# A change to a kernel

A Trainium2 kernel in raw Bass for eight cores. Each change is traced through the code before it is run; then its result is given, and at the end why.

## The inputs

From the reference program:

~~~python
kernel_name = 'mk_xattn_seq_d4_seqx_r4_b9c2e9'
~~~

The reference program's inputs, by name, type and shape, before any split over the cores:

~~~text
x: float32 [8, 256, 256]
ctx_768: float32 [8, 77, 192]
mask_BxS2_if1: int32 [8, 77]
L0_xattn_ln1_g: float32 [256]
L0_xattn_ln1_b: float32 [256]
L0_xattn_ln2_g: float32 [256]
L0_xattn_ln2_b: float32 [256]
L0_xattn_ln3_g: float32 [256]
L0_xattn_ln3_b: float32 [256]
L0_xattn_sa_wq: float32 [256, 1024]
L0_xattn_sa_wk: float32 [256, 1024]
L0_xattn_sa_wv: float32 [256, 1024]
L0_xattn_sa_wo: float32 [1024, 256]
L0_xattn_sa_bo: float32 [256]
L0_xattn_ca_wq: float32 [256, 1024]
L0_xattn_ca_wk: float32 [192, 1024]
L0_xattn_ca_wv: float32 [192, 1024]
L0_xattn_ca_wo: float32 [1024, 256]
L0_xattn_ca_bo: float32 [256]
L0_xattn_ff_w1: float32 [256, 2048]
L0_xattn_ff_b1: float32 [2048]
L0_xattn_ff_w2: float32 [1024, 256]
L0_xattn_ff_b2: float32 [256]
L1_xattn_wq1: float32 [1024, 256]
L1_xattn_wk1: float32 [1024, 256]
L1_xattn_wv1: float32 [1024, 256]
L1_xattn_wo1: float32 [256, 1024]
L1_xattn_bo1: float32 [256]
L1_xattn_wq2: float32 [1024, 256]
L1_xattn_wk2: float32 [1024, 192]
L1_xattn_wv2: float32 [1024, 192]
L1_xattn_wo2: float32 [256, 1024]
L1_xattn_bo2: float32 [256]
L1_xattn_w_geglu: float32 [2048, 256]
L1_xattn_b_geglu: float32 [2048]
L1_xattn_w_ffout: float32 [256, 1024]
L1_xattn_b_ffout: float32 [256]
L1_xattn_ln1_g: float32 [256]
L1_xattn_ln1_b: float32 [256]
L1_xattn_ln2_g: float32 [256]
L1_xattn_ln2_b: float32 [256]
L1_xattn_ln3_g: float32 [256]
L1_xattn_ln3_b: float32 [256]
L2_xattn_Wq: float32 [256, 2048]
L2_xattn_Wk: float32 [192, 2048]
L2_xattn_Wv: float32 [192, 2048]
L2_xattn_Wo: float32 [2048, 256]
L2_xattn_gamma: float32 [256]
L2_xattn_beta: float32 [256]
L3_xattn_ln1_g: float32 [256]
L3_xattn_ln1_b: float32 [256]
L3_xattn_ln2_g: float32 [256]
L3_xattn_ln2_b: float32 [256]
L3_xattn_ln3_g: float32 [256]
L3_xattn_ln3_b: float32 [256]
L3_xattn_Wq1: float32 [256, 1024]
L3_xattn_Wk1: float32 [256, 1024]
L3_xattn_Wv1: float32 [256, 1024]
L3_xattn_Wo1: float32 [1024, 256]
L3_xattn_bo1: float32 [256]
L3_xattn_Wq2: float32 [256, 1024]
L3_xattn_Wk2: float32 [192, 1024]
L3_xattn_Wv2: float32 [192, 1024]
L3_xattn_Wo2: float32 [1024, 256]
L3_xattn_bo2: float32 [256]
L3_xattn_Wff1: float32 [256, 2048]
L3_xattn_bff1: float32 [2048]
L3_xattn_Wff2: float32 [1024, 256]
L3_xattn_bff2: float32 [256]
~~~

## The kernel

This version passes the check below. Parts that the changes do not touch are left out, as marked.

~~~python
import numpy as np
import concourse.bass as bass
from concourse import mybir
F32 = mybir.dt.float32
F32R = mybir.dt.float32r
I32 = mybir.dt.int32
ALU = mybir.AluOpType
ACT = mybir.ActivationFunctionType
AX = mybir.AxisListType
P = 128
NCORES = 8
SEQ, DM = 256, 256
NKEY, DCTX = 77, 192
KEYP = NKEY + 1
HEADS, DH = 16, 64
DATT = HEADS * DH
SCALE = DH ** -0.5
PAIRS = HEADS // 2
DFF = 4 * DM
FFT = DFF // P
MHEADS, MDH = 8, 256
MPAIRS = MHEADS // 2
MSCALE = MDH ** -0.5
# ... lines 24 to 29 stand in the diff
NWHOLE = 6
EPS = 1e-5
MASKED = 2.0 ** 127
BLOCKS = 3
PHASES = [("self", 0), ("cross", 0), ("ff", 0), ("self", 1), ("cross", 1), ("ff", 1), ("masked", 0),
          ("self", 2), ("cross", 2), ("ff", 2)]
MASKED_PHASE = 6
WARM_PRODUCTS = 5
IDLE_PRODUCTS = {8: 17, 9: 17}
EARLY_CONTEXT = MASKED_PHASE + 2
FOLD_AFTER = {1: 0, 2: 1, 4: 2, 5: 3}
FOLD_NAMES = ("MK", "MQ", "MV", "MO")
CHUNKS_OF = {
    "self": ["QK0", "V0", "QK1", "V1", "O0", "QK2", "QK3", "O1"],
    "cross": ["Q0", "O0", "Q1", "O1"],
    "ff": ["GA0", "GA1", "D0", "GA2", "GA3", "D1"],
    "masked": [],
}
CONTEXT = ["K0", "V0", "K1", "V1"]
SPLIT_NAMES = [(_g, _n) for _g, (_kind, _) in enumerate(PHASES) for _n in CHUNKS_OF[_kind]]
WHOLE_NAMES = []
for _g in (1, 2, 4, 5):
    if PHASES[_g][0] == "cross":
        WHOLE_NAMES += [(_g, _n) for _n in CONTEXT]
    WHOLE_NAMES += [(_g, f"{FOLD_NAMES[FOLD_AFTER[_g]]}{_u}") for _u in range(MPAIRS)]
WHOLE_NAMES += [(EARLY_CONTEXT, _n) for _n in CONTEXT]
WHOLE_AFTER = {11: 1, 12: 1, 13: 1, 14: 1, 15: 1, 16: 1, 20: 1, 22: 2, 23: 1, 25: 1, 26: 3, 31: 4, 39: 3, 40: 1, 44: 3, 48: 3}
STREAM = []
for _n, _name in enumerate(SPLIT_NAMES):
    STREAM.append(_name)
    _done = sum(WHOLE_AFTER[_k] for _k in WHOLE_AFTER if _k < _n)
    STREAM += WHOLE_NAMES[_done:_done + WHOLE_AFTER.get(_n, 0)]
INDEX = {key: i for i, key in enumerate(STREAM)}
NCHUNKS = len(STREAM)
WHOLE = [INDEX[key] for key in WHOLE_NAMES]
SPLIT = [INDEX[key] for key in SPLIT_NAMES]
NTH = {i: n for part in (WHOLE, SPLIT) for n, i in enumerate(part)}
BY_VECTOR = SPLIT[0:3]
BY_POOL = SPLIT[3:]
BY_SCALAR = SPLIT[0:5]
# ... lines 70 to 77 stand in the diff
        return nc.alloc_sbuf_tensor(name, shape, dtype)
    def ps(name):
        return nc.alloc_psum_tensor(name, [P, 512], F32)
    X = sb("X", [P, JT, DM])
    W = sb("W", [P, NSLOT, 2, CHUNK], F32R)
    stage = sb("stage", [P, NSTAGE, CHUNK])
    ident = sb("ident", [P, P])
    lnT = sb("lnT", [P, 2, BLOCKS * 3, KT])
    ffb = sb("ffb", [P, BLOCKS, 2 * FFT])
    bias = sb("bias", [P, 2, DM])
    mln = sb("mln", [P, 2, DM])
    halves = sb("halves", [P, JT])
    bnst = sb("bnst", [P, JT, 9])
    mv = sb("mv", [P, JT, 2])
    rstd = sb("rstd", [P, JT])
    xhat = sb("xhat", [P, JT, DM])
    xT = xhat[:, :, :].rearrange("p j d -> p (j d)").rearrange("p (k t) -> p k t", k=KT)
    hTh, hTl = sb("hTh", [P, KT, SEQ], F32R), sb("hTl", [P, KT, SEQ], F32R)
    kT = sb("kT", [P, PAIRS, 2, KEYP])
    foldT, mkT = sb("foldT", [P, 2 * MHEADS, KEYP]), sb("mkT", [P, 2 * MHEADS, KEYP])
    W32 = sb("W32", [P, NWHOLE, CHUNK])
    qkh, qkl = sb("qkh", [P, 2, 512], F32R), sb("qkl", [P, 2, 512], F32R)
    qkT = sb("qkT", [P, 2, 512])
    V = sb("V", [P, JT, HEADS, DH])
    mv_ = V[0:KEYP, :, :, :].rearrange("p j i d -> p (j i d)")
    Vc = sb("Vc", [NKEY, HEADS, DH])
    prob = sb("prob", [P, 2, 512])
    negmax = sb("negmax", [P, 2, 4])
# ... lines 106 to 114 stand in the diff
    bankS = [ps("S0"), ps("S1")]
    bankT = [ps("T0"), ps("T1")]
    bankQ, bankO, bankM, bankA = ps("Q"), ps("O_ps"), ps("M"), ps("A")
    accum = bankA[:, :].rearrange("p (j d) -> p j d", j=JT)
    def down_sum(g, j):
        return bankO[:, 0:DM] if g == len(PHASES) - 1 and j == 1 else accum[:, j, :]
    scorebank = [bankS[0], bankS[1], bankQ, bankO]
    headbank = [bankS[0], bankS[1], bankM]
    foldbank = {"cross": [bankS[0], bankT[0], bankS[0], bankS[1]], "ff": [bankO, bankQ, bankS[0], bankA],
                "last": [bankO, bankQ, bankT[0], bankA]}
    valuebank = [bankT[0], bankT[1], bankO, bankA]
    gatebank, upbank = [bankT[0], bankT[1], bankQ], [bankS[0], bankS[1], bankM]
    maskedbank = [bankM, bankT[1]]
    keybank = [bankQ, bankO]
    qkbank = [bankQ, bankM]
    x_loaded = [sem("x_loaded0"), sem("x_loaded1")]
    ln_loaded, ctx_loaded, ffb_loaded, mask_loaded, mln_loaded = [
        sem(n) for n in ("ln_loaded", "ctx_loaded", "ffb_loaded", "mask_loaded", "mln_loaded")]
    consts_made, mask_ready, warm_made = sem("consts_made"), sem("mask_ready"), sem("warm_made")
    keys_zeroed, eps_made = sem("keys_zeroed"), sem("eps_made")
    stage_loaded = [sem(f"stage_loaded{i}") for i in range(NSTAGE)]
    scalar_high, vector_split, pool_split = sem("scalar_high"), sem("vector_split"), sem("pool_split")
    pool_high = sem("pool_high")
    bias_loaded = [sem("bias_loaded0"), sem("bias_loaded1")]
    ctx_padded = sem("ctx_padded")
    whole_loaded = [sem(f"whole_loaded{i}") for i in range(NWHOLE)]
    xT_by_act, xT_by_dve = sem("xT_by_act"), sem("xT_by_dve")
    stored = sem("stored")
    x_done, xb_done = sem("x_done"), sem("xb_done")
    bn_ready, ln_stats, rstd_ready = sem("bn_ready"), sem("ln_stats"), sem("rstd_ready")
    xhat_centred, xhat_by_act = sem("xhat_centred"), sem("xhat_by_act")
    xhat_ready, xT_ready, hT_ready = sem("xhat_ready"), sem("xT_ready"), sem("hT_ready")
    hTh_by_act, hTh_by_dve, hT32_by_act, hT32_by_dve = (
        sem("hTh_by_act"), sem("hTh_by_dve"), sem("hT32_by_act"), sem("hT32_by_dve"))
    fold_ready, fold_done = sem("fold_ready"), sem("fold_done")
    S = {}
    for kind, names in {
        "self": "qk_ready qk_high qk_split v_ready v_by_act v_by_dve s_ready max_ready exp_done sum_inv p_norm "
                "pT_ready pT_by_act pT_by_dve o_ready o_high o_split o_step",
        "cross": "k_ready k_copied v_ready v_copied q_ready q_copied s_ready "
                 "max_ready exp_done sum_inv p_norm pT_ready pT_copied o_ready o_high o_split o_step",
        "ff": "a_ready g_ready gelu_done f_ready f_high f_split f_step",
        "masked": "s_ready max_ready exp_done sum_inv p_norm pT_ready pT_copied o_step r_ready y_ready",
    }.items():
        S[kind] = {n: sem(f"{kind}_{n}") for n in names.split()}
    went_on = {nc.gpsimd.engine: sem("pool_went_on"), nc.vector.engine: sem("dve_went_on")}
    def after(eng, semaphore, count):
        if count > 0:
            eng.wait_ge(semaphore, count)
    def hold(eng, semaphore, count):
        eng.wait_ge(semaphore, count)
# ... lines 166 to 168 left out
    def released(i):
        g, name = STREAM[i]
# ... lines 171 to 174 left out
        if kind == "self":
            return {"Q": (s["qk_ready"], PAIRS * blk + 2 * n + 2), "V": (s["v_ready"], 4 * blk + 2 * n + 2),
                    "O": (s["o_step"], PAIRS * blk + 4 * n + 4)}[name[0]]
        if kind == "cross":
            return {"Q": (s["q_ready"], PAIRS * blk + 4 * n + 4), "K": (s["k_ready"], 2 * blk + n + 1),
                    "V": (s["v_ready"], 2 * blk + n + 1), "O": (s["o_step"], PAIRS * blk + 4 * n + 4)}[name[0]]
# ... lines 181 to 183 left out
    def high(i):
        return W[0:rows_of(i), NTH[i] % NSLOT, 0, :]
    def low(i):
        return W[0:rows_of(i), NTH[i] % NSLOT, 1, :]
    def staged(i):
        return stage[0:rows_of(i), NTH[i] % NSTAGE, :]
    def stage_arrival(i):
        return stage_loaded[NTH[i] % NSTAGE], 16 * (NTH[i] // NSTAGE + 1)
    def whole(i):
        return W32[0:rows_of(i), NTH[i] % NWHOLE, :]
    def arrive(pe, g, name):
        i = INDEX[g, name]
        if i in WHOLE:
            pe.wait_ge(whole_loaded[NTH[i] % NWHOLE], 16 * (NTH[i] // NWHOLE + 1))
        else:
            pe.wait_ge(*split_of(i))
    def w_tile(g, name, lo, n):
        i = INDEX[g, name]
        return high(i)[:, lo:lo + n], low(i)[:, lo:lo + n]
    def whole_tile(g, name, lo, n):
        return whole(INDEX[g, name])[:, lo:lo + n]
# ... lines 205 to 208 left out
    def product_early(pe, terms, late, high_there, low_there, starts=(0,), between=lambda: None):
        low_passes = []
        for n, (o, lhs, rhs, _) in enumerate(terms):
            if n < len(high_there):
                pe.wait_ge(*high_there[n])
            nc.tensor.matmul(o, lhs[0], rhs[0], start=(n in starts), stop=False, skip_group_check=True)
            nc.tensor.matmul(o, *((lhs[1], rhs[0]) if late else (lhs[0], rhs[1])), start=False, stop=False,
                             skip_group_check=True)
        between()
        for n, (o, lhs, rhs, last) in enumerate(terms):
            if n < len(low_there):
                pe.wait_ge(*low_there[n])
            low_passes.append(nc.tensor.matmul(o, *((lhs[0], rhs[1]) if late else (lhs[1], rhs[0])), start=False,
                                               stop=last, skip_group_check=True))
# ... lines 223 to 229 left out
    def turnbank(g):
        return {"self": (bankM, bankS[1]), "cross": (bankT[0], bankT[1]), "ff": (bankM, bankQ),
# ... lines 232 to 248 left out
    def weigh_pair(pe, s, p, bank, heads, keys, values, there, at=0):
        for k, v in enumerate(values):
            for hh in range(2):
                if k == 0 and hh < len(there):
                    pe.wait_ge(*there[hh])
                m = nc.tensor.matmul(bank[hh * DH:(hh + 1) * DH, at:at + SEQ], v[:, 2 * p + hh, :],
                                     probT[0:keys, heads[hh][0], heads[hh][1] + k * SEQ:heads[hh][1] + (k + 1) * SEQ],
                                     start=(k == 0), stop=(k == len(values) - 1), skip_group_check=True)
# ... lines 257 to 267 left out
    def pe_self(pe, g):
        s, r = S["self"], PHASES[g][1]
        def qk(p):
# ... lines 271 to 274 left out
            if p == 0:
                after(pe, fold_done, folded_before(g) - 1)
                if g + 1 == EARLY_CONTEXT:
                    pe.wait_ge(S["cross"]["k_copied"], 2 * r + 1)
# ... lines 279 to 281 left out
            if p == 0 and g == 0:
                for n, (q, h) in enumerate(((0, 0), (0, 1), (1, 0))):
                    for k in range(KT):
                        for half in range(2):
# ... lines 286 to 292 left out
                            m = nc.tensor.matmul(o, lhs[q], rhs[h], start=(n == 0 and k == 0 and half == 0),
                                                 stop=(n == 2 and k == KT - 1), skip_group_check=True)
# ... lines 295 to 298 left out
        def values(n):
            half, j = n // 2, n % 2
            if n == 0 and g + 1 == EARLY_CONTEXT:
                pe.wait_ge(S["cross"]["v_copied"], 2 * r + 1)
            if n == 0 and g == 0:
                pe.wait_ge(scalar_high, 2 * BY_SCALAR.index(INDEX[g, "V0"]) + 2)
                w = [w_tile(g, "V0", k * 512, 512) for k in range(KT)]
                for m, (h, q) in enumerate(((0, 0), (1, 0), (0, 1))):
                    for j in range(JT):
                        for k in range(KT):
                            if m == 2 and j == 0 and k == 0:
                                arrive(pe, g, "V0")
                            v = nc.tensor.matmul(valuebank[j][:, :], hT_tokens(j)[k][h], w[k][q], start=(m == 0 and k == 0),
                                                 stop=(m == 2 and k == KT - 1), skip_group_check=True)
# ... lines 313 to 317 left out
            if j == 0:
                arrive(pe, g, f"V{half}")
            if n == 2 and g + 1 == EARLY_CONTEXT:
                pe.wait_ge(S["cross"]["k_copied"], 2 * r + 2)
            if n == 3:
                after(pe, fold_done, folded_before(g))
            for k in range(KT):
                m = product(valuebank[n][:, :], hT_tokens(j)[k], w_tile(g, f"V{half}", k * 512, 512),
                            start=(k == 0), stop=(k == KT - 1))
            m.then_inc(s["v_ready"], 1)
        def scores(p):
            pe.wait_ge(s["qk_high"], PAIRS * r + p + 1)
            if p == 0:
                after(pe, fold_done, folded_before(g))
                if g + 1 == EARLY_CONTEXT:
                    pe.wait_ge(S["cross"]["v_copied"], 2 * r + 2)
# ... lines 334 to 337 left out
            for n, (q, k) in enumerate(((qkh, qkh), (qkl, qkh), (qkh, qkl))):
                if n == 1:
                    pe.wait_ge(s["qk_split"], PAIRS * r + p + 1)
                for j in range(JT):
                    for hh, i in enumerate(halves_):
                        m = nc.tensor.matmul(headbank[(2 * p + hh) % 3][:, j * SEQ:(j + 1) * SEQ],
                                             q[i, u, j * P:(j + 1) * P], k[i, u, SEQ:2 * SEQ],
                                             start=(n == 0 and j == 0), stop=(n == 2), skip_group_check=True)
# ... lines 346 to 349 left out
                pe.wait_ge(s[("v_by_act", "v_by_dve")[h]], 2 * r + 1)
            else:
                pe.wait_ge(s[("pT_by_act", "pT_by_dve")[h % 2]], PAIRS * r + h // 2)
            for k in range(JT):
                for j in range(JT):
                    t = nc.tensor.transpose(bankT[h % 2][:, k * SEQ + j * P:k * SEQ + (j + 1) * P],
                                            prob[:, h % 2, j * SEQ + k * P:j * SEQ + (k + 1) * P],
                                            ident[:, :])
            t.then_inc(s["pT_ready"], 1)
        def weigh(p):
            after(pe, s["o_split"], PAIRS * r + p)
            if p == 0:
                pe.wait_ge(s["v_by_act"], 2 * r + 2)
                pe.wait_ge(s["v_by_dve"], 2 * r + 2)
            there = [(s[n], PAIRS * r + p + 1) for n in ("pT_by_act", "pT_by_dve")]
            weigh_pair(pe, s, p, bankO, [(0, 0), (1, 0)], P, [V[:, j, :, :] for j in range(JT)], there)
        qk(0)
        values(0)
        values(1)
        scores(0)
        qk(1)
        values(2)
        values(3)
        for p in range(PAIRS):
            if p + 1 < PAIRS:
                scores(p + 1)
            turn(2 * p)
            if p == PAIRS - 1:
                o_project(pe, s, g, r, PAIRS - 3)
            turn(2 * p + 1)
            if p + 2 < PAIRS:
                qk(p + 2)
            elif p + 2 == PAIRS and g + 1 != EARLY_CONTEXT:
                cross_keys(pe, g + 1, 0)
            if p >= 1 and p < PAIRS - 3 or p == PAIRS - 1:
                o_project(pe, s, g, r, p - 1)
            elif p == (PAIRS - 2 if g + 1 == EARLY_CONTEXT else PAIRS - 3):
                o_project(pe, s, g, r, PAIRS - 4)
            weigh(p)
        if g + 1 != EARLY_CONTEXT:
            cross_values(pe, g + 1, 0, (0,))
        o_project(pe, s, g, r, PAIRS - 1)
        if g + 1 != EARLY_CONTEXT:
            cross_values(pe, g + 1, 0, (1, 2, 3))
            cross_keys(pe, g + 1, 1)
        if g + 1 in FOLD_AFTER:
            fold_unit(pe, g + 1, 0, (0,))
        pe_turn_x(pe, g + 1)
        if g + 1 in FOLD_AFTER:
            fold_unit(pe, g + 1, 0, (1,))
    def cross_keys(pe, g, half):
# ... lines 401 to 414 stand in the diff
        return (bankS[1], bankA)[half]
    def cross_values(pe, g, half, quarters=range(4)):
        s, r = S["cross"], PHASES[g][1]
        if 0 in quarters:
            arrive(pe, g, f"V{half}")
        for q in quarters:
            n, c = q // CT * SEQ, q % CT
            m = nc.tensor.matmul(cross_valuebank(g, half)[0:NKEY, n:n + SEQ], ctx[:, c, 0:NKEY],
                                 whole_tile(g, f"V{half}", c * 512 + n, SEQ), start=(c == 0), stop=(c == CT - 1))
        if 3 in quarters:
            m.then_inc(s["v_ready"], 1)
    def pe_cross(pe, g):
        s, r = S["cross"], PHASES[g][1]
        def query(p):
            if p % 4 == 0:
                arrive(pe, g, f"Q{p // 4}")
            after(pe, s["q_copied"], PAIRS * r + p - 1)
            terms = [(query_bank(p), w_tile(g, f"Q{p // 4}", k * 512 + (p % 4) * P, P), hT[k], k == KT - 1)
                     for k in range(KT)]
            product_early(pe, terms, 1, (), ())[-1].then_inc(s["q_ready"], 1)
        def first_queries():
            arrive(pe, g, "Q0")
            after(pe, s["q_copied"], PAIRS * r)
            terms = [(query_bank(p), w_tile(g, "Q0", k * 512 + p * P, P), hT[k], k == KT - 1)
                     for p in range(2) for k in range(KT)]
            low = product_early(pe, terms, 1, *hT_there(g), starts=(0, KT))
            for p in range(2):
                low[KT * p + KT - 1].then_inc(s["q_ready"], 1)
        def scores(p):
            if p in (0, PAIRS // 2):
                pe.wait_ge(s["k_copied"], 2 * r + 1 + p // (PAIRS // 2))
            if p >= 2:
                pe.wait_ge(s["p_norm"], PAIRS * r + p - 1)
            if p == 0 and g in FOLD_AFTER:
                pe.wait_ge(fold_done, folded_before(g) + 1)
            if p == 1:
                pe.wait_ge(s["v_copied"], 2 * r + 1)
            u = p % 2
            pe.wait_ge(s["q_copied"], PAIRS * r + p + 1)
            for j in range(JT):
                m = nc.tensor.matmul(bankS[u][:, j * 2 * KEYP:(j + 1) * 2 * KEYP], qkT[:, u, j * P:(j + 1) * P],
                                     kT[:, p, :, :].rearrange("p e c -> p (e c)"), start=True, stop=True)
            m.then_inc(s["s_ready"], 1)
        def turn(p):
            pe.wait_ge(s["p_norm"], PAIRS * r + p + 1)
            if p >= 2:
                pe.wait_ge(s["pT_copied"], PAIRS * r + p - 1)
            turn_quad(p % 2, bankT[p % 2]).then_inc(s["pT_ready"], 1)
        def weigh(p):
            after(pe, s["o_split"], PAIRS * r + p - p % 2)
            if p == 0:
                pe.wait_ge(s["v_copied"], 2 * r + 2)
                pe.wait_ge(s["k_copied"], 2 * r + 2)
            weigh_pair(pe, s, p, bankM if p == PAIRS - 1 else bankO, [(p % 2, 0), (p % 2, SEQ)], NKEY, [Vc[:, :, :]],
                       [(s["pT_copied"], PAIRS * r + p + 1)], 0 if p == PAIRS - 1 else p % 2 * SEQ)
        first_queries()
        scores(0)
        query(2)
        scores(1)
        if g != EARLY_CONTEXT:
            pe.wait_ge(x_done, JT * g)
            cross_values(pe, g, 1)
        query(3)
        for a in range(0, PAIRS, 2):
            for p in (a, a + 1):
                if p + 2 < PAIRS:
                    scores(p + 2)
                turn(p)
            for p in (a, a + 1):
                if p + 4 < PAIRS:
                    query(p + 4)
            last = a + 2 == PAIRS
            for p in (a, a + 1):
                if p >= 2:
                    o_project(pe, s, g, r, p - 2)
                if last:
                    weigh(p)
            for p in (a, a + 1):
                if not last:
                    weigh(p)
        o_project(pe, s, g, r, PAIRS - 2)
        o_project(pe, s, g, r, PAIRS - 1)
        pe_fold(pe, g)
    def query_bank(p):
        return qkbank[p % 2][:, 0:SEQ]
    def turn_quad(u, bank):
        for j in range(JT):
            for hh in range(2):
                i, o = 2 * j + hh, quad_of(j, hh)
                t = nc.tensor.transpose(bank[0:NKEY, o * P:(o + 1) * P], prob[:, u, i * NKEY:(i + 1) * NKEY], ident[:, :])
        return t
    def folded_before(g):
        return MPAIRS * sum(i < g for i in FOLD_AFTER)
    def fold_bank(g, u):
        return foldbank["last" if g + 1 == MASKED_PHASE else PHASES[g][0]][u]
    def fold_unit(pe, g, u, parts=(0, 1)):
        stage_ = FOLD_AFTER[g]
        name = f"{FOLD_NAMES[stage_]}{u}"
        if 0 in parts:
            arrive(pe, g, name)
        bank = fold_bank(g, u)
        if bank is bankA:
            pe.wait_ge(x_done, JT * (g + 1))
# ... lines 518 to 529 stand in the diff
                    i = 2 * k + hh
                    for d in range(2):
                        m = nc.tensor.matmul(bank[:, i * KEYP:(i + 1) * KEYP],
                                             whole_tile(g, name, (2 * hh + d) * DM + k * P, P),
                                             foldT[:, 4 * u + 2 * hh + d, :], start=(d == 0), stop=(d == 1))
        else:
            for hh in range(2):
                for d in range(2):
                    m = nc.tensor.matmul(bank[0:KEYP, hh * DM:(hh + 1) * DM], foldT[:, 4 * u + 2 * hh + d, :],
                                         whole_tile(g, name, (2 * hh + d) * DM, DM), start=(d == 0), stop=(d == 1))
        if 1 in parts:
            m.then_inc(fold_ready, 1)
    def pe_fold(pe, g):
        ahead = MPAIRS - 2 if g + 1 == MASKED_PHASE else MPAIRS - 1
        if g in FOLD_AFTER:
            for u in range(1, ahead):
                fold_unit(pe, g, u)
        if g + 1 < len(PHASES):
            pe_turn_x(pe, g + 1)
        if g in FOLD_AFTER:
            for u in range(ahead, MPAIRS):
                fold_unit(pe, g, u)
    def pe_ff(pe, g):
        s, r = S["ff"], PHASES[g][1]
        def up(i):
            if i % 2 == 0:
                arrive(pe, g, f"GA{i // 2}")
            after(pe, s["f_split"], FFT * r + i - 2)
            if i < 2:
                after(pe, fold_done, folded_before(g) - 1 + i)
            terms = [(bank[i % 3][:, 0:SEQ], w_tile(g, f"GA{i // 2}", half * 512 + k * 256 + (i % 2) * P, P), hT[k],
                      k == KT - 1) for half, bank in enumerate((gatebank, upbank)) for k in range(KT)]
            if i == 0:
                there = [[signal for signal in part for half in range(2)] for part in hT_there(g)]
                low = product_early(pe, [terms[half * KT + k] for k in range(KT) for half in range(2)], 1, *there,
                                    starts=(0, 1))
                low[-2].then_inc(s["g_ready"], 1)
            else:
                low = product_early(pe, terms[:KT], 1, (), ()) + product_early(pe, terms[KT:], 1, (), ())
                low[KT - 1].then_inc(s["g_ready"], 1)
            low[-1].then_inc(s["a_ready"], 1)
        def down(i):
            if i % 4 == 0:
                arrive(pe, g, f"D{i // 4}")
            if i == 0:
                after(pe, x_done, JT * g)
            rhs = w_tile(g, f"D{i // 4}", (i % 4) * DM, DM)
            terms = [(down_sum(g, j), [f[:, i % 2, j * P:(j + 1) * P] for f in (qkh, qkl)], rhs, i == FFT - 1)
                     for j in range(JT)]
            there = (s["f_high"], FFT * r + i + 1), (s["f_split"], FFT * r + i + 1)
            if (g, i) == (len(PHASES) - 1, FFT - 1):
# ... lines 581 to 595 left out
    def pe_masked(pe, g):
        s = S["masked"]
        def scores(u):
            if u == 0:
                pe.wait_ge(fold_done, MPAIRS * 2)
            for j in range(JT):
                o = scorebank[u][:, j * 2 * KEYP:(j + 1) * 2 * KEYP]
                for k in range(KT):
                    if u == 0 and j == 0:
                        pe.wait_ge((xT_by_act, xT_by_dve)[k], 1)
                    m = nc.tensor.matmul(o, xT[:, k, j * P:(j + 1) * P],
                                         mkT[:, 4 * u + 2 * k:4 * u + 2 * k + 2, :].rearrange("p i c -> p (i c)"),
                                         start=False, stop=(k == KT - 1), skip_group_check=True)
# ... lines 609 to 615 left out
        def weigh(u):
# ... lines 617 to 619 left out
            for j in range(JT):
                for hh in range(2):
                    i = quad_of(j, hh)
                    m = nc.tensor.matmul(accum[:, j, :], probT[0:NKEY, u % 2, i * P:(i + 1) * P],
                                         mv_[0:NKEY, (2 * u + hh) * MDH:(2 * u + hh + 1) * MDH],
                                         start=(u == 0 and j == 0 and hh == 0), stop=(u == MPAIRS - 1 and hh == 1),
                                         skip_group_check=True)
            m.then_inc(s["o_step"], 1)
        def mask(u):
# ... lines 629 to 632 left out
            for j in range(JT):
                nc.tensor.matmul(scorebank[u][:, j * 2 * KEYP:(j + 1) * 2 * KEYP], ones[:, :],
                                 maskrow[:, :, :].rearrange("p e c -> p (e c)"), start=(j == 0), stop=False,
                                 skip_group_check=True)
# ... lines 637 to 658 left out
    def act_split(act, i, halves_=range(2)):
        for half in halves_:
            if half == 0:
                act.wait_ge(*stage_arrival(i))
            part = slice(half * CHUNK // 2, (half + 1) * CHUNK // 2)
# ... lines 664 to 681 left out
    def act_o_high(act, s, r, p, bank=bankO):
        act.wait_ge(s["o_ready"], PAIRS * r + p + 1)
        after(act, s["o_step"], PAIRS * r + p - 1)
        copy(oTh[:, p % 2, :], bank[:, 0:SEQ]).then_inc(s["o_high"], 1)
    def act_bias(act, g):
        n = norms(g) + 1
        if PHASES[g][0] != "masked" and n < norms(len(PHASES) - 1):
            after(act, xb_done, n - 1)
            act.dma_start(bias[:, n % 2, :], bias_in[n:n + 1, :].partition_broadcast(P)).then_inc(bias_loaded[n % 2], 16)
    def act_k_copy(act, r, half):
        s = S["cross"]
# ... lines 693 to 698 left out
    def act_cross_v(act, g, half):
        s, r = S["cross"], PHASES[g][1]
        act.wait_ge(s["v_ready"], 2 * r + half + 1)
        copy(Vc[:, 8 * half:8 * half + 8, :], bank_pairs(cross_valuebank(g, half), NKEY)).then_inc(s["v_copied"], 1)
    def act_self(act, g):
        s, r = S["self"], PHASES[g][1]
        c = S["cross"]
# ... lines 706 to 714 left out
        def exps(h):
            act.wait_ge(s["max_ready"], HEADS * r + h + 1)
            u, hh = h // 2 % 2, h % 2
            bank = headbank[h % 3]
            for j in range(JT):
                e = nc.scalar.activation(bank[:, j * SEQ:(j + 1) * SEQ],
                                         bank[:, j * SEQ:(j + 1) * SEQ], ACT.Exp,
# ... lines 722 to 759 left out
    def value_columns(keys, j, half):
        return V[0:keys, j, 8 * half:8 * half + 8, :]
    def bank_pairs(bank, keys):
        return bank[0:keys, :].rearrange("p (i d) -> p i d", i=8)
    def key_columns(half, e):
        rows_ = slice(e * DH, (e + 1) * DH)
        return (kT[rows_, half * 4:(half + 1) * 4, e, :],
                keybank[half][rows_, 0:4 * KEYP].rearrange("p (i c) -> p i c", i=4))
    def act_cross(act, g):
        s, r = S["cross"], PHASES[g][1]
# ... lines 770 to 805 left out
    def exp_tiles(u, bank, j):
        for hh in range(2):
            i = 2 * j + hh
            scores = bank[:, i * KEYP:i * KEYP + NKEY]
# ... lines 810 to 813 left out
    def act_fold_copy(act, g, u):
# ... lines 815 to 817 left out
        if stage_ == 3:
            i = copy(mv_[:, 512 * u:512 * (u + 1)], source[0:KEYP, :])
        else:
            i = nc.scalar.activation((mkT if stage_ == 1 else foldT)[:, 4 * u:4 * u + 4, :],
                                     source[:, 0:4 * KEYP].rearrange("p (i c) -> p i c", i=4), ACT.Copy,
                                     scale=MSCALE if stage_ == 1 else 1.0)
        i.then_inc(fold_done, 1)
    def act_fold(act, g, before_last=lambda: None, table=None):
# ... lines 826 to 831 left out
        if folds and PHASES[g][0] != "cross":
# ... lines 833 to 880 left out
    def dve_split(dve, i, halves_=range(2)):
        for half in halves_:
            dve.wait_ge(scalar_high, 2 * BY_SCALAR.index(i) + half + 1)
            part = slice(half * CHUNK // 2, (half + 1) * CHUNK // 2)
# ... lines 885 to 898 left out
    def gain_of(g, k):
        kind, blk = PHASES[g]
        row = blk * 3 + ("self", "cross", "ff").index(kind)
        return lnT[:, 0, row, k:k + 1], lnT[:, 1, row, k:k + 1]
    def gain_of(g, k):
        kind, blk = PHASES[g]
        row = blk * 3 + ("self", "cross", "ff").index(kind)
        return lnT[:, 0, row, k:k + 1], lnT[:, 1, row, k:k + 1]
    def dve_hT_low(dve, g):
        n = norms(g)
        first, second = [bank[:, 0:SEQ] for bank in turnbank(g)]
# ... lines 910 to 925 left out
    def dve_mask(dve):
        dve.wait_ge(mask_loaded, 16)
        dve.wait_ge(consts_made, 2)
        for e in range(2):
            i = nc.vector.tensor_scalar(mask32[:, e, 0:NKEY], maskint[:, :], 0.0, 1.0, ALU.not_equal, ALU.subtract)
        i.then_inc(mask_ready, 1)
        dve.wait_ge(mask_ready, 1)
        nc.vector.tensor_scalar(maskrow[:, :, :], mask32[:, :, :], MASKED, None, ALU.mult).then_inc(mask_ready, 1)
        nc.vector.tensor_copy(ones[:, :], ones32[:, :]).then_inc(mask_ready, 1)
    def dve_o_low(dve, s, r, p, bank=bankO):
        dve.wait_ge(s["o_high"], PAIRS * r + p + 1)
        minus(oTl[:, p % 2, :], bank[:, 0:SEQ], oTh[:, p % 2, :]).then_inc(s["o_split"], 1)
# ... lines 938 to 944 left out
    def dve_self(dve, g):
        s, r = S["self"], PHASES[g][1]
        c = S["cross"]
# ... lines 948 to 1000 left out
    def quad(u):
        return prob[:, u, 0:4 * NKEY].rearrange("p (i k) -> p i k", i=4)
    def bank_quad(bank):
        return bank[:, 0:4 * KEYP].rearrange("p (i k) -> p i k", i=4)[:, :, 0:NKEY]
    def dve_cross(dve, g):
        s, r = S["cross"], PHASES[g][1]
# ... lines 1007 to 1039 left out
    def normalise_quad(dve, s, done, p, bank):
# ... lines 1041 to 1043 left out
        nc.vector.tensor_tensor(quad(p % 2), bank_quad(bank), rsum[:, p % 2, :].unsqueeze(2).broadcast_to([P, 4, NKEY]),
                                ALU.mult).then_inc(s["p_norm"], 1)
    def pT_copy_quad(dve, s, done, p, bank):
        dve.wait_ge(s["pT_ready"], done + p + 1)
        nc.vector.tensor_copy(probT[0:NKEY, p % 2, :], bank[0:NKEY, :]).then_inc(s["pT_copied"], 1)
# ... lines 1049 to 1097 left out
            nc.vector.scalar_tensor_tensor(X[:, j, :], X[:, j, :], mv[:, j, 0:1], mln[:, 0, :], ALU.subtract, ALU.mult)\
                .then_inc(s["y_ready"], 1)
        dve.wait_ge(rstd_ready, g + 1)
        for j in range(JT):
            dve.wait_ge(s["y_ready"], j + 1)
            nc.vector.scalar_tensor_tensor(X[:, j, :], X[:, j, :], rstd[:, j:j + 1], mln[:, 1, :], ALU.mult, ALU.add)\
                .then_inc(x_done, 1)
        dve_stats(dve, g + 1, lambda j: (x_done, JT * g + j + 1))
        dve_xhat(dve, g + 1)
        dve_hT_low(dve, g + 1)
    def pool_rsqrt(pool, g):
        hold(pool, ln_stats, JT * (g + 1))
        nc.gpsimd.tensor_tensor(rstd[:, :], mv[:, :, 1], halves[:, :], ALU.pow).then_inc(rstd_ready, 1)
    def pool_bias(pool, g):
        n = norms(g) - 1
        hold(pool, xhat_ready, n + 1)
        hold(pool, bias_loaded[n % 2], 16 * (n // 2 + 1))
        nc.gpsimd.tensor_tensor(X[:, :, :], X[:, :, :], bias[:, n % 2:n % 2 + 1, :].broadcast_to([P, JT, DM]), ALU.add)\
            .then_inc(xb_done, 1)
    def pool_stream(pool, g, chunks, between):
        if PHASES[g][0] != "masked":
            hold(pool, xhat_ready, norms(g))
        for n, i in enumerate(chunks):
            if n == 2:
                between()
            if i in BY_SCALAR:
                hold(pool, scalar_high, 2 * BY_SCALAR.index(i) + 2)
            else:
                pool.wait_ge(*stage_arrival(i))
                if NTH[i] >= NSLOT:
                    pool.wait_ge(*released(SPLIT[NTH[i] - NSLOT]))
                nc.gpsimd.tensor_copy(high(i), staged(i)).then_inc(pool_high, 1)
                hold(pool, pool_high, NTH[i] - len(BY_SCALAR) + 1)
            nc.gpsimd.tensor_tensor(low(i), staged(i), high(i).bitcast(F32), ALU.subtract).then_inc(pool_split, 1)
        if len(chunks) <= 2:
            between()
    def pool_between(pool, g):
        kind = PHASES[g][0]
        if kind != "masked":
            pool_bias(pool, g)
    PE = {"self": pe_self, "cross": pe_cross, "ff": pe_ff, "masked": pe_masked}
    ACTE = {"self": act_self, "cross": act_cross, "ff": act_ff, "masked": act_masked}
    DVE = {"self": dve_self, "cross": dve_cross, "ff": dve_ff, "masked": dve_masked}
    x_tiles = x_in.rearrange("(t p) d -> p t d", p=P)
    out_tiles = out.rearrange("(t p) d -> p t d", p=P)
    with nc.Block() as block:
        @block.sync
        def _(sp):
            sp.dma_start(X[:, 0, :], x_tiles[:, 0, :]).then_inc(x_loaded[0], 16)
            sp.dma_start(lnT[:, :, :, :], ln_in).then_inc(ln_loaded, 16)
            for i in range(NCHUNKS):
# ... lines 1149 to 1161 stand in the diff
                    sp.dma_start(ffb[:, :, :], ffb_in).then_inc(ffb_loaded, 16)
                    for n in range(2):
                        sp.dma_start(mln[:, n, :], mln_in[n:n + 1, :].partition_broadcast(P)).then_inc(mln_loaded, 16)
            for j in range(JT):
                sp.wait_ge(x_done, JT * (len(PHASES) - 1) + j + 1)
                sp.dma_start(out_tiles[:, j, :], X[:, j, :]).then_inc(stored, 16)
            sp.wait_ge(stored, 16 * JT)
        @block.gpsimd
        def _(pool):
            nc.gpsimd.memset(ident[:, :], 0.0).then_inc(consts_made, 1)
# ... lines 1172 to 1178 stand in the diff
            streamed = 0
            for g, (kind, _) in enumerate(PHASES):
                if kind != "masked":
                    pool_rsqrt(pool, g)
                pool_stream(pool, g, [i for i in BY_POOL if streamed <= NTH[i] < SPLIT_BY[g]], lambda: pool_between(pool, g))
                streamed = SPLIT_BY[g]
                if kind == "masked":
                    pool_rsqrt(pool, g)
        @block.scalar
        def _(act):
            act.dma_start(X[:, 1, :], x_tiles[:, 1, :]).then_inc(x_loaded[1], 16)
            act.dma_start(maskint[:, :], mask_in).then_inc(mask_loaded, 16)
            act.wait_ge(warm_made, 1)
            nc.scalar.activation(warm[:, 1:2], warm[:, 0:1], ACT.Exp)
            act_xhat(act, 0)
            act.wait_ge(ln_loaded, 16)
            act_hT_high(act, 0)
            act_split(act, BY_SCALAR[0])
            act_split(act, BY_SCALAR[1])
            for g, (kind, _) in enumerate(PHASES):
                ACTE[kind](act, g)
        @block.vector
        def _(dve):
            nc.vector.memset(warm[:, :], 0.0).then_inc(warm_made, 1)
            nc.vector.memset(prob[:, 0, 0:SEQ], 0.0).then_inc(warm_made, 1)
            nc.vector.memset(bnst[:, :, 6:8], 0.0).then_inc(eps_made, 1)
# ... lines 1205 to 1210 stand in the diff
            dve_hT_low(dve, 0)
            dve_split(dve, BY_VECTOR[0])
            dve_mask(dve)
            dve_split(dve, BY_VECTOR[1])
            for g, (kind, _) in enumerate(PHASES):
                DVE[kind](dve, g)
        @block.tensor
        def _(pe):
            pe.wait_ge(warm_made, 2)
            for _ in range(WARM_PRODUCTS):
                nc.tensor.matmul(bankM[:, 0:SEQ], prob[:, 0, 0:P], prob[:, 0, 0:SEQ], start=True, stop=True)
            pe.wait_ge(consts_made, 3)
            pe_turn_x(pe, 0)
            for _ in range(WARM_PRODUCTS):
                nc.tensor.matmul(bankS[0][:, 0:P], ident[:, :], ident[:, :], start=True, stop=True)
            for g, (kind, _) in enumerate(PHASES):
# ... lines 1227 to 1238 stand in the diff
            c[f"QK{n}"] = side_by_side(cols(w["q"], P, 256 * n, 256) + cols(w["k"], P, 256 * n, 256))
        for n in range(2):
            c[f"V{n}"] = side_by_side(cols(w["v"], P, 512 * n, 512))
# ... lines 1242 to 1248 stand in the diff
    if kind == "ff":
        for n in range(4):
            c[f"GA{n}"] = side_by_side(cols(w["up"], P, DFF + 256 * n, 256) + cols(w["up"], P, 256 * n, 256))
        for n in range(2):
# ... lines 1253 to 1260 stand in the diff
def kernel(**inputs):
    import concourse.bacc as bacc
    from concourse.bass_utils import run_bass_kernel_spmd
    a = {k: np.asarray(v) for k, v in inputs.items()}
    names = {
        "L0_xattn_": (["sa_wq", "sa_wk", "sa_wv", "sa_wo", "ca_wq", "ca_wk", "ca_wv", "ca_wo", "ff_w1", "ff_w2"], False),
        "L1_xattn_": (["wq1", "wk1", "wv1", "wo1", "wq2", "wk2", "wv2", "wo2", "w_geglu", "w_ffout"], True),
        "L3_xattn_": (["Wq1", "Wk1", "Wv1", "Wo1", "Wq2", "Wk2", "Wv2", "Wo2", "Wff1", "Wff2"], False),
    }
    parts = {}
    for blk, (pre, (ns, turned)) in enumerate(names.items()):
        w = [a[pre + n].T if turned else a[pre + n] for n in ns]
        parts["self", blk] = chunks_of_phase("self", dict(zip("qkvo", w[0:4])))
        parts["cross", blk] = chunks_of_phase("cross", dict(zip("qkvo", w[4:8])))
        parts["ff", blk] = chunks_of_phase("ff", {"up": w[8], "down": w[9]})
    folds = chunks_of_phase("masked", {n: a[f"L2_xattn_W{n}"] for n in "qkvo"})
    w = np.stack([folds[n] if n[0] == "M" else parts[PHASES[g]][n] for g, n in STREAM])
    blocks = ("L0_xattn_", "L1_xattn_", "L3_xattn_")
    ln = np.stack([np.stack([a[f"{pre}ln{i}_{c}"] for pre in blocks for i in (1, 2, 3)]) for c in "gb"])
    ln = ln.reshape(2, BLOCKS * 3, KT, P).transpose(3, 0, 1, 2)
    ffb = np.stack([a["L0_xattn_ff_b1"], a["L1_xattn_b_geglu"], a["L3_xattn_bff1"]])
    ffb = ffb.reshape(BLOCKS, 2 * FFT, P).transpose(2, 0, 1)
# ... lines 1283 to 1296 stand in the diff
    build(nc, *args, out)
    result = run_bass_kernel_spmd(nc, per_core, core_ids=list(range(NCORES)))
    return np.stack([result.results[c]["out"] for c in range(NCORES)])
~~~

## The check

Each version is built for the chip and then run in the instruction-level simulator with its race detector on. The run must end, and the outputs must be finite and agree with the reference within bounds. A version can fail by a data race, a semaphore race, a deadlock, NaN or inf, wrong values, a read of memory that it has not written, or a refusal by the build. The simulator fills memory that was never written with NaN and refuses most reads of bytes that still belong to an earlier tile.

## Change 1, to the kernel above

~~~diff
--- before.py
+++ after.py
@@ -24,6 +24,8 @@
 JT = SEQ // P
 KT = DM // P
 CROWS, CT = 96, DCTX // 96
+TAIL = DCTX - P
+KEYCOLS = 4 * P + 2 * P
 CHUNK = 1024
 NSLOT = 12
 NSTAGE = 5
@@ -70,8 +72,11 @@
 SPLIT_BY = [13, 20, 25, 35, 40, 45, 48, 54, 54, 54]
 def rows_of(i):
     g, name = STREAM[i]
-    return CROWS if name[:2] in ("MK", "MV") or (PHASES[g][0] == "cross" and name[0] in "KV") else P
-def build(nc, x_in, w_in, ctx_in, mask_in, ln_in, ffb_in, bias_in, mln_in, out):
+    return CROWS if PHASES[g][0] == "cross" and name[0] == "V" else P
+def cols_of(i):
+    g, name = STREAM[i]
+    return KEYCOLS if name[:2] in ("MK", "MV") or name[0] == "K" else CHUNK
+def build(nc, x_in, w_in, ctx_in, ctxt_in, mask_in, ln_in, ffb_in, bias_in, mln_in, out):
     def sem(name):
         return nc.alloc_semaphore(name)
     def sb(name, shape, dtype=F32):
@@ -106,9 +111,10 @@
     probT = sb("probT", [P, 2, 512])
     sums, rsum = sb("sums", [P, 2, 4]), sb("rsum", [P, 2, 4])
     oTh, oTl = sb("oTh", [P, 2, SEQ], F32R), sb("oTl", [P, 2, SEQ], F32R)
-    ctx = sb("ctx", [CROWS, CT, KEYP])
+    ctx = sb("ctx", [CROWS, CT, NKEY])
+    ctxt = sb("ctxt", [P, 3, KEYP])
     maskint = sb("maskint", [1, NKEY], I32)
-    mask32 = sb("mask32", [1, 2, KEYP])
+    mask32 = foldT[0:1, 0:2, :]
     maskrow = sb("maskrow", [1, 2, KEYP], F32R)
     ones32, ones = sb("ones32", [1, P]), sb("ones", [1, P], F32R)
     warm = sb("warm", [P, 2])
@@ -401,14 +407,18 @@
         s, r = S["cross"], PHASES[g][1]
         arrive(pe, g, f"K{half}")
         if r == 0 and half == 0:
-            pe.wait_ge(ctx_loaded, 16)
-            pe.wait_ge(ctx_padded, 1)
-        for i in range(4):
-            for c in range(CT):
-                m = nc.tensor.matmul(keybank[half][:, i * KEYP:(i + 1) * KEYP],
-                                     whole_tile(g, f"K{half}", c * 512 + i * P, P), ctx[:, c, :],
-                                     start=(c == 0), stop=(c == CT - 1))
+            pe.wait_ge(ctx_loaded, 64)
+            pe.wait_ge(ctx_padded, 3)
+        for two in range(2):
+            m = context_tiles(g, f"K{half}", keybank[half], two)
         m.then_inc(s["k_ready"], 1)
+    def context_tiles(g, name, bank, two):
+        for i in (2 * two, 2 * two + 1):
+            nc.tensor.matmul(bank[:, i * KEYP:(i + 1) * KEYP], whole_tile(g, name, i * P, P), ctxt[:, 0, :],
+                             start=(i == 0), stop=False, skip_group_check=True)
+        return nc.tensor.matmul(bank[:, 2 * two * KEYP:(2 * two + 2) * KEYP], whole_tile(g, name, (4 + two) * P, P),
+                                ctxt[:, 1:3, :].rearrange("p b c -> p (b c)"), start=False, stop=True,
+                                skip_group_check=True)
     def cross_valuebank(g, half):
         if g == EARLY_CONTEXT:
             return (bankT[0], bankS[0])[half]
@@ -518,12 +528,8 @@
         if stage_ > 0 and stage_ != 2:
             pe.wait_ge(fold_done, MPAIRS * (stage_ - 1) + u + 1)
         if stage_ in (0, 2):
-            for i in range(4):
-                if i // 2 not in parts:
-                    continue
-                for c in range(CT):
-                    m = nc.tensor.matmul(bank[:, i * KEYP:(i + 1) * KEYP], whole_tile(g, name, c * 512 + i * P, P),
-                                         ctx[:, c, :], start=(c == 0), stop=(c == CT - 1))
+            for two in parts:
+                m = context_tiles(g, name, bank, two)
         elif stage_ == 1:
             for k in range(KT):
                 for hh in range(2):
@@ -1149,13 +1155,17 @@
                 if i in WHOLE:
                     if NTH[i] >= NWHOLE:
                         sp.wait_ge(*released(WHOLE[NTH[i] - NWHOLE]))
-                    sp.dma_start(whole(i), w_in[i, 0:rows_of(i), :]).then_inc(whole_loaded[NTH[i] % NWHOLE], 16)
+                    sp.dma_start(whole(i)[:, 0:cols_of(i)], w_in[i, 0:rows_of(i), 0:cols_of(i)]).then_inc(whole_loaded[NTH[i] % NWHOLE], 16)
                 else:
                     if NTH[i] >= NSTAGE:
                         sp.wait_ge(*split_of(SPLIT[NTH[i] - NSTAGE]))
                     sp.dma_start(staged(i), w_in[i, 0:rows_of(i), :]).then_inc(stage_loaded[NTH[i] % NSTAGE], 16)
                 if i == SPLIT[len(CHUNKS_OF["self"]) - 1]:
-                    sp.dma_start(ctx[:, :, 0:NKEY], ctx_in).then_inc(ctx_loaded, 16)
+                    sp.dma_start(ctx[:, :, :], ctx_in).then_inc(ctx_loaded, 16)
+                    sp.dma_start(ctxt[:, 0, 0:NKEY], ctxt_in[0:P, :]).then_inc(ctx_loaded, 16)
+                    for n in range(2):
+                        sp.dma_start(ctxt[n * TAIL:(n + 1) * TAIL, 1 + n, 0:NKEY], ctxt_in[P:DCTX, :])\
+                            .then_inc(ctx_loaded, 16)
                     for n in range(2):
                         sp.dma_start(bias[:, n, :], bias_in[n:n + 1, :].partition_broadcast(P))\
                             .then_inc(bias_loaded[n], 16)
@@ -1172,7 +1182,6 @@
             nc.gpsimd.memset(halves[:, :], -0.5)
             nc.gpsimd.memset(ones32[:, :], 1.0)
             nc.gpsimd.memset(mask32[:, :, :], 0.0).then_inc(consts_made, 1)
-            nc.gpsimd.memset(ctx[:, :, NKEY:KEYP], 0.0).then_inc(ctx_padded, 1)
             pool.wait_ge(consts_made, 2)
             nc.gpsimd.affine_select(out=ident[:, :], in_=ident[:, :], compare_op=ALU.not_equal, fill=1.0, base=0,
                                     pattern=[[-1, P]], channel_multiplier=1).then_inc(consts_made, 1)
@@ -1205,6 +1214,9 @@
             nc.vector.memset(bnst[:, :, 8:9], DM * EPS).then_inc(eps_made, 1)
             dve.wait_ge(eps_made, 2)
             nc.vector.memset(kT[:, :, :, :], 0.0).then_inc(keys_zeroed, 1)
+            nc.vector.memset(ctxt[:, :, NKEY:KEYP], 0.0).then_inc(ctx_padded, 1)
+            for n in range(2):
+                nc.vector.memset(ctxt[n * TAIL:(n + 1) * TAIL, 2 - n, 0:NKEY], 0.0).then_inc(ctx_padded, 1)
             dve_stats(dve, 0, lambda j: (x_loaded[j], 16))
             dve_xhat(dve, 0)
             dve.wait_ge(ln_loaded, 16)
@@ -1227,12 +1239,16 @@
                 PE[kind](pe, g)
 def side_by_side(parts):
     c = np.concatenate(parts, axis=1)
+    c = np.concatenate([c, c[:, :CHUNK - c.shape[1]]], axis=1)
     return np.concatenate([c, c[:P - len(c)]]) if len(c) < P else c
 def chunks_of_phase(kind, w):
     def cols(m, rows, lo, n):
         return [m[k:k + rows, lo:lo + n] for k in range(0, len(m), rows)]
     def tall(m, n):
         return side_by_side([m[P * (4 * n + i):P * (4 * n + i + 1)] for i in range(4)])
+    def context_tiles(m, lo):
+        tails = [np.concatenate([m[P:, lo + n:lo + n + P], m[P:, lo + n + P:lo + n + 2 * P]]) for n in (0, 2 * P)]
+        return side_by_side([m[:P, lo:lo + 512]] + tails)
     c = {}
     if kind == "self":
         for n in range(4):
@@ -1242,7 +1258,7 @@
             c[f"O{n}"] = tall(w["o"], n)
     if kind == "cross":
         for n in range(2):
-            c[f"K{n}"] = side_by_side(cols(w["k"], CROWS, 512 * n, 512))
+            c[f"K{n}"] = context_tiles(w["k"], 512 * n)
             c[f"V{n}"] = side_by_side(cols(w["v"], CROWS, 512 * n, 512))
             c[f"Q{n}"] = side_by_side(cols(w["q"], P, 512 * n, 512))
             c[f"O{n}"] = tall(w["o"], n)
@@ -1253,8 +1269,8 @@
             c[f"D{n}"] = tall(w["down"], n)
     if kind == "masked":
         for u in range(MPAIRS):
-            c[f"MK{u}"] = side_by_side(cols(w["k"], CROWS, 512 * u, 512))
-            c[f"MV{u}"] = side_by_side(cols(w["v"], CROWS, 512 * u, 512))
+            c[f"MK{u}"] = context_tiles(w["k"], 512 * u)
+            c[f"MV{u}"] = context_tiles(w["v"], 512 * u)
             c[f"MQ{u}"] = tall(w["q"].T, u)
             c[f"MO{u}"] = tall(w["o"], u)
     return c
@@ -1283,14 +1299,16 @@
     bias = np.stack([a[n] for n in (
         "L0_xattn_sa_bo", "L0_xattn_ca_bo", "L0_xattn_ff_b2", "L1_xattn_bo1", "L1_xattn_bo2", "L1_xattn_b_ffout",
         "L3_xattn_bo1", "L3_xattn_bo2", "L3_xattn_bff2")])
-    ctx = a["ctx_768"].transpose(0, 2, 1).reshape(NCORES, CT, CROWS, NKEY).transpose(0, 2, 1, 3)
+    ctxt = a["ctx_768"].transpose(0, 2, 1)
+    ctx = ctxt.reshape(NCORES, CT, CROWS, NKEY).transpose(0, 2, 1, 3)
     shared = {"w_in": w, "ln_in": ln, "ffb_in": ffb, "bias_in": bias,
               "mln_in": np.stack([a["L2_xattn_gamma"], a["L2_xattn_beta"]])}
     shared = {n: np.ascontiguousarray(v) for n, v in shared.items()}
     per_core = [{"x_in": np.ascontiguousarray(a["x"][c]), "ctx_in": np.ascontiguousarray(ctx[c]),
+                 "ctxt_in": np.ascontiguousarray(ctxt[c]),
                  "mask_in": np.ascontiguousarray(a["mask_BxS2_if1"][c:c + 1]), **shared} for c in range(NCORES)]
     nc = bacc.Bacc("TRN2", target_bir_lowering=False, num_devices=NCORES)
-    order = ("x_in", "w_in", "ctx_in", "mask_in", "ln_in", "ffb_in", "bias_in", "mln_in")
+    order = ("x_in", "w_in", "ctx_in", "ctxt_in", "mask_in", "ln_in", "ffb_in", "bias_in", "mln_in")
     args = [nc.dram_tensor(n, per_core[0][n].shape, mybir.dt.from_np(per_core[0][n].dtype), kind="ExternalInput").ap()
             for n in order]
     out = nc.dram_tensor("out", (SEQ, DM), F32, kind="ExternalOutput").ap()
~~~

### Trace

1. The diff, in order.
 - New constants: `TAIL` = 192-128 = 64, `KEYCOLS` = 4*128+2*128 = 768.
 - `rows_of` gives 96 only for cross V chunks; new `cols_of` gives 768 for K, MK, MV; `build` takes `ctxt_in`.
 - `ctx` loses its pad column; new `ctxt` [128,3,78]; `mask32` becomes a view of `foldT`.
 - `cross_keys` and fold stages 0 and 2 call `context_tiles`; the waits become `ctx_loaded` 64 and `ctx_padded` 3.
 - SP loads 768 columns of those chunks and issues four context DMAs.
 - The Pool memset of the `ctx` pad goes; three DVE memsets of `ctxt` come.
 - Host: `side_by_side` pads the width, K/MK/MV are repacked, `ctxt_in` is passed.

2. Host packing. The new chunk is `[m[:P, lo:lo+512]] + tails`. For n=0 a tail stacks `m[128:192, lo:lo+128]` over `m[128:192, lo+128:lo+256]`: 128 rows by 128 columns; n=256 does the same for tiles 2 and 3. The width is 512+256 = 768, and the pad `c[:, :CHUNK - 768]` adds 256, giving 1024. Chunks already 1024 wide append zero columns. Cross V still has 96 rows, and its row pad follows. All chunks are [128,1024], so `np.stack` holds. Columns 768..1023 are neither loaded nor needed: the highest read is `(4 + 1) * P` to 768.

3. Arithmetic of `context_tiles`, two=0. i=0 multiplies weight columns 0..127 by `ctxt[:, 0, :]` (context rows 0..127) into bank columns 0..77; i=1 fills 78..155. The third product uses weight columns 512..639, K=128, with moving `ctxt[:, 1:3, :]` of 156 columns into 0..155. Block 1 has the tail context on partitions 0..63 and must be zero on 64..127; block 2 is the opposite. Columns 0..77 thus get the tail of tile 0 and 78..155 that of tile 1. For two=1, tiles 2 and 3 use columns 640..767 and bank columns 156..311. Column 77 of each block is zero, so the padded key remains zero. The result has the old layout i*78.

4. Are the accumulate bits right with `start=(i == 0)` alone? The Trainium skill's PSUM page says the first flagged product clears bits over the whole 2 KiB bank and the written quadrants, and an unflagged write onto a clear bit overwrites. i=0 has M=128, hence all four quadrants; columns 78..311 are clear. i=1, 2 and 3 overwrite, and the tail products find set bits and add. Every first write in 156..311 comes after that clear. In the `cross_keys` loop nothing intervenes.

5. The split fold is the harder case: `fold_unit(pe, g + 1, 0, (0,))`, then `pe_turn_x(pe, g + 1)`, then `(1,)`. Can the transposes set bits in columns 156..311 of the fold bank? `pe_self` goes to g+1 = 1 or 4, cross phases; `foldbank["cross"][0]` is `bankS[0]`, while `turnbank` for cross is `bankT[0], bankT[1]`. The banks differ, so the bits survive. `m` is bound in both calls, since `for two in parts` runs once in each, and `fold_ready` is raised once, by part 1. Units 1 to 3 run both halves together. Closed.

6. Who writes every byte of `ctxt`? DMAs: block 0, all partitions, columns 0..76; n=0 partitions 0..63 of block 1; n=1 partitions 64..127 of block 2. Memsets: column 77 of all three blocks; n=0 partitions 0..63 of block 2 (`2 - n`); n=1 partitions 64..127 of block 1. The cover is complete and no byte has two writers, so DMA and memset need no mutual order. Memsets starting at 0 and 64 in SBUF on fp32 are legal VectorE writes.

7. Counts. `ctx_loaded` receives ctx, block 0 and two tails: 4*16 = 64. The DMA page warns that partial sums over DMAs sharing a semaphore prove nothing, but the wait is for the full total. `ctx_padded` receives 1+2 = 3. The first reader is `cross_keys(pe, 1, 0)` inside self phase 0, with r=0 and half=0, which waits for both. `cross_values`, later on the same PE queue, reads `ctx[:, c, 0:NKEY]` and is covered. The removed Pool memset wrote only the old pad, which no printed line now reads.

8. Could the deeper wait hang? The memsets precede `dve_stats` and need only `eps_made`, so DVE reaches them freely. SP issues the DMAs after chunk `SPLIT[7]`, in the place where the old load stood; the new ones wait for nothing. No cycle appears.

9. The alias `mask32 = foldT[0:1, 0:2, :]`, shape [1,2,78]. Pool memsets it, raising `consts_made` to 2; `dve_mask` waits 2, writes 77 columns of each row, then reads all 156 into `maskrow` after `mask_ready` 1. Can ACT overwrite foldT rows 0 and 1 before that read? The first fold copy needs the fold work of phase 1, whose unit 0 PE issues at the end of self phase 0. DVE issues `dve_mask` before `dve_split(dve, BY_VECTOR[1])` and before the phase loop; the skill's PSUM page calls VectorE's queue strict FIFO. PE needs the split of the second self chunk, long before its first fold product, and ACT copies fold output produced by PE. The read is thus ordered ahead through vector split, PE and fold. In the masked phase `mask` reads `maskrow`, not the view, so overwriting is harmless. `gpsimd.memset` on an SBUF view is legal.

10. Space, in bytes per partition. X, xhat, bias, mln 8192; W 98304; stage 20480; W32 24576; ident 512; lnT and ffb 336; small statistics 104; hTh/hTl 4096; kT, foldT, mkT 14976; qkh, qkl, qkT 12288; V and Vc 12288; prob and probT 8192; negmax, sums, rsum 96; oTh/oTl 4096; ctx 616; ctxt 936; maskint 308; maskrow 624; ones 1024; warm 8. The total is 212052. The SBUF page gives about 208 KiB (224-16). The margin is about 800; rounding each tensor to 32 bytes costs about 204. Against the old version the growth is 936-624-8 = 304. It fits, though not by much.

11. DMA shapes: `whole(i)[:, 0:cols_of(i)]` and `w_in[i, 0:rows, 0:cols]` agree at [128,768], [96,1024] for V and [128,1024] for MQ/MO. Slot release still hangs on `k_ready` or fold counts, raised by the final tail product of each bank; PE completes products in order, so earlier reads of the slot are done.

12. Weighing. No fault was found. The riskiest access is the unflagged write of tiles 2 and 3 in the split fold, closed by `turnbank` giving `bankT` while `foldbank` gives `bankS[0]`; second comes the `foldT` alias, closed by the DVE-to-PE-to-ACT chain. The small SBUF margin and the unprinted lines leave some doubt. The forecast is a pass.

Verdict before the run: it passes the check (chance of passing: 89 in 100).

### Result

The version passed the check. It also gave the right result on a Trainium2 chip.

## Why change 1 passed

A near version failed with a data race:

~~~text
RaceCondition: Serialization hazard (Pool instruction with Q7 core 4 writing SBUF partitions 64-79 then Pool instruction with Q7 core 0 writing SBUF partitions 64-79): the earlier instruction is Pool instruction #9 and engine Pool is only synchronized with Pool instructions through #4 when the current instruction issues; two Q7 cores both reading, or both writing, the same 16 SBUF partitions at the same time can corrupt data and hang the Pool engine (seen on trn2 hardware). Make the Pool engine wait for the earlier instruction's completion before it issues the current one.
Earlier instruction:
[cut]
~~~

From that version to this one:

~~~diff
--- before.py
+++ after.py
@@ -416,5 +416,5 @@
         for i in (2 * two, 2 * two + 1):
             nc.tensor.matmul(bank[:, i * KEYP:(i + 1) * KEYP], whole_tile(g, name, i * P, P), ctxt[:, 0, :],
-                             start=True, stop=False, skip_group_check=True)
+                             start=(i == 0), stop=False, skip_group_check=True)
         return nc.tensor.matmul(bank[:, 2 * two * KEYP:(2 * two + 2) * KEYP], whole_tile(g, name, (4 + two) * P, P),
                                 ctxt[:, 1:3, :].rearrange("p b c -> p (b c)"), start=False, stop=True,
@@ -1183,7 +1183,4 @@
             nc.gpsimd.memset(ones32[:, :], 1.0)
             nc.gpsimd.memset(mask32[:, :, :], 0.0).then_inc(consts_made, 1)
-            nc.gpsimd.memset(ctxt[:, :, NKEY:KEYP], 0.0).then_inc(ctx_padded, 1)
-            for n in range(2):
-                nc.gpsimd.memset(ctxt[n * TAIL:(n + 1) * TAIL, 2 - n, 0:NKEY], 0.0).then_inc(ctx_padded, 1)
             pool.wait_ge(consts_made, 2)
             nc.gpsimd.affine_select(out=ident[:, :], in_=ident[:, :], compare_op=ALU.not_equal, fill=1.0, base=0,
@@ -1218,4 +1215,7 @@
             dve.wait_ge(eps_made, 2)
             nc.vector.memset(kT[:, :, :, :], 0.0).then_inc(keys_zeroed, 1)
+            nc.vector.memset(ctxt[:, :, NKEY:KEYP], 0.0).then_inc(ctx_padded, 1)
+            for n in range(2):
+                nc.vector.memset(ctxt[n * TAIL:(n + 1) * TAIL, 2 - n, 0:NKEY], 0.0).then_inc(ctx_padded, 1)
             dve_stats(dve, 0, lambda j: (x_loaded[j], 16))
             dve_xhat(dve, 0)
~~~

The rule, from the message: a Pool instruction must wait for an earlier one if different Q7 cores in the two both read, or both write, the same 16 partitions. In a Pool compute instruction the cores are counted from the operand's start partition, not from partition 0.

The near version put the padding memsets on Pool with no wait between them. `nc.gpsimd.memset(ctxt[n * TAIL:(n + 1) * TAIL, 2 - n, 0:NKEY], 0.0)` at n=1 starts at partition 64, so core 0 writes 64-79. A full-height memset from partition 0 has core 4 there. The message is cut before the text of either instruction. The memsets of `ident` and `halves` are full height too, but the earlier one is likely `ctxt[:, :, NKEY:KEYP]`: it is the fifth Pool instruction in the printed order, which fits #9 after #4. Their bytes are disjoint; sharing the partitions suffices.

Here these memsets are `nc.vector.memset`, so no Q7 core runs them. The printed Pool operands that remain start at partition 0, which fixes each core's partitions. PE still waits for `ctx_padded` 3.

The other risk is the accumulate bits. With `start=(i == 0)` the bank is cleared once, so tiles 1 to 3 overwrite and the tails add. By the skill's PSUM page, the near version's `start=True` would clear the preceding tile's bits, so the tail product would overwrite its partial sum. That is not run: the message reports only the race.

The trace in hindsight. Step 4 decided the bit question and step 6 the cover of `ctxt`. No step that decides the verdict proves false. Step 11 is too broad in one clause: by the printed lines a cross V slot is released on `v_ready`, and the MQ and MO folds end without a tail product. Recounted: 768 columns, 4*16 = 64, 1+2 = 3, last bank column 311, total 212052 bytes, margin about 800, rounding 204, growth 304; all stand.

The trace never asked why the memsets sit on VectorE, so the Pool-core hazard of the near version went unexamined.

Step 5 rests on the left-out body of `pe_turn_x`; step 9 on the left-out `split_of` for the link from `dve_split` to PE; step 11 on left-out lines of `released`. The pass settles the SBUF margin for the build and these orders for the simulator; the chip run gave a right result.

To carry over. When padding memsets are added, check which engine runs them: on Pool, a memset starting at partition 64 beside a full-height one starting at 0 puts two cores on the same partitions and needs a completion wait or an explicit drain, even for disjoint bytes. When several sums are open at once in the same quadrants of one PSUM bank, check that only the first product issued there carries `start`; the old code could flag each tile because it finished one tile's sum before starting the next.
